# A change to a kernel

A Trainium2 kernel in Tile for eight cores. Each change is traced through the code before it is run; then its result is given, and at the end why.

## The inputs

From the reference program:

~~~python
kernel_name = 'mk_metaformer_d1_conv_nchw256_95ed28'
~~~

The reference program's inputs, by name, type and shape, before any split over the cores:

~~~text
x: bfloat16 [1, 256, 96, 96]
L0_conv_Wq: bfloat16 [256, 256]
L0_conv_bq: bfloat16 [256]
L0_conv_Wk: bfloat16 [256, 256]
L0_conv_bk: bfloat16 [256]
L0_conv_Wv: bfloat16 [256, 256]
L0_conv_bv: bfloat16 [256]
L0_ffn_attention_mask: bfloat16 [8, 1, 1, 4096]
L0_ffn_wr: bfloat16 [256, 1]
L0_ffn_br: bfloat16 [1]
L0_ffn_w1: bfloat16 [256, 1024]
L0_ffn_b1: bfloat16 [1024]
L0_ffn_w2: bfloat16 [1024, 256]
L0_ffn_b2: bfloat16 [256]
~~~

## The kernel

This version passes the check below.

~~~python
import contextlib
import numpy as np
import ml_dtypes
from concourse import mybir, bass
from concourse.libnrt import PhysicalAddress, get_fabric
from concourse.replica_groups import logical_to_physical_core_id
BF = mybir.dt.bfloat16
F32 = mybir.dt.float32
F16 = mybir.dt.float16
ALU = mybir.AluOpType
ACTF = mybir.ActivationFunctionType
AX = mybir.AxisListType
ET = mybir.EngineType
C, H, W = 256, 96, 96
NT = 1152
KSEL = 4607
NF = 23
def input_shard_spec():
    return {}
def _freqs():
    paired = [(0, 0), (0, 1), (1, 0), (1, 1), (1, -1)]
    single = [(-2, l) for l in (-2, -1, 0, 1)] + [(k, -2) for k in (-1, 0, 1)]
    return paired, single
def _bases():
    paired, single = _freqs()
    ana = np.zeros((8, 9, 128, NF), np.float64)
    syn = np.zeros((8, NF, 2, NT), np.float64)
    for r in range(8):
        h = np.concatenate([np.repeat(32 * t + 4 * r + np.arange(4), 96) for t in range(3)])
        w = np.tile(np.arange(96), 12)
        j = 0
        for (k, l) in paired + single:
            th = 2 * np.pi * ((k * h + l * w) % 96) / 96.0
            cs, sn = np.cos(th), np.sin(th)
            is_single = (k, l) in single
            m = 1.0 if (is_single or (k, l) == (0, 0)) else 2.0
            ana[r, :, :, j] = cs.reshape(9, 128)
            syn[r, j, 0] = m * cs
            if is_single:
                syn[r, j, 1] = sn
            j += 1
            if (k, l) == (0, 0):
                continue
            ana[r, :, :, j] = sn.reshape(9, 128)
            syn[r, j, 0] = m * sn
            if is_single:
                syn[r, j, 1] = -cs
            j += 1
        assert j == NF
    b = ml_dtypes.bfloat16
    return ana.transpose(0, 2, 1, 3).astype(b).copy(), syn.astype(b).copy()
def _root_of(arm):
    base = arm.logical - arm.logical % 8
    z = PhysicalAddress.from_phys(logical_to_physical_core_id(base, arm.node_id_4), node_id=arm.node_id_4)
    mask = get_fabric().get_dma_mask(arm.pa.rid, int(arm.pa.se_id), z.rid, int(z.se_id))
    return z, mask
def kernel(tc, ins, outs):
    nc = tc.nc
    x, out = ins["x"], outs[0]
    pre, ffn = "L0_conv_", "L0_ffn_"
    v, a, g, pe = nc.vector, nc.scalar, nc.gpsimd, nc.tensor
    ana_np, syn_np = _bases()
    ana_d = nc.inline_tensor(ana_np, name="ana_basis")
    syn_d = nc.inline_tensor(syn_np, name="syn_basis")
    id_d = nc.inline_tensor(np.eye(128).astype(ml_dtypes.bfloat16), name="ident")
    pcol_d = nc.inline_tensor(np.arange(128, dtype=np.float32).reshape(128, 1).copy(), name="pcol")
    with (
        tc.sbuf_pool(name="sb", bufs=1) as sb,
        tc.sbuf_pool(name="wk", bufs=3) as wk,
        tc.psum_pool(name="psC", bufs=1) as psC,
        tc.tile_pool(name="dr", bufs=1, space=bass.MemoryType.DRAM) as dr,
        tc.manual_schedule(engines={ET.PE, ET.Activation, ET.DVE, ET.Pool, ET.SP}),
    ):
        stack = contextlib.ExitStack()
        upper = contextlib.ExitStack()
        psA = stack.enter_context(tc.psum_pool(name="psA", bufs=2))
        psB = upper.enter_context(tc.psum_pool(name="psB", bufs=3))
        def pA(name="pa"):
            return psA.tile([128, 2, 512], F32, name=name, tag="A")
        def fill(ap, n):
            for _ in range(n):
                pe.matmul(ap, ones[:], ones[:, 0:1].to_broadcast([128, ap.shape[-1]]), start=True, stop=True)
        def pB(shape, dt=F32, name="pb"):
            return psB.tile(shape, dt, name=name, tag="B")
        def pC(shape, dt=F32, name="pc"):
            return psC.tile(shape, dt, name=name, tag="C")
        def recip_b(dst, src):
            with nc.allow_low_precision(reason="the factor multiplies bf16 data"):
                v.reciprocal(dst, src)
        ident = sb.tile([128, 128], BF, name="ident")
        a.dma_start(out=ident[:], in_=id_d[:])
        wv_n = sb.tile([128, 2, 256], BF, name="wv_n")
        wq_n = sb.tile([128, 2, 256], BF, name="wq_n")
        ones = sb.tile([128, 128], BF, name="ones")
        v.memset(ones[:], 1.0)
        mcol = sb.tile([128, 1], BF, name="mcol")
        v.memset(mcol[:], 1.0 / 256)
        eps1 = sb.tile([128, 1], F32, name="eps1")
        v.memset(eps1[:], 1e-6)
        eps2 = sb.tile([128, 1], F32, name="eps2")
        v.memset(eps2[:], 1e-5)
        m1025 = sb.tile([128, 1], F32, name="m1025")
        v.memset(m1025[:], -1025.0)
        bq_p = sb.tile([1, 261], BF, name="bq_p")
        bq3 = sb.tile([128, 768], BF, name="bq3")
        g.memset(bq3[:], 0.0)
        g.memset(bq3[32:33, :], 1.0)
        fc = sb.tile([128, 2, 128], BF, name="fc")
        g.memset(fc[:], 0.0)
        cmo = sb.tile([128, 128], BF, name="cmo")
        v.memset(cmo[:], -1.0 / 256)
        warm = sb.tile([128, 1], F32, name="warm")
        a.activation(warm[:], eps1[:], ACTF.Sqrt)
        xc = sb.tile([128, 2, 3, 384], BF, name="xc")
        xv = x[0].rearrange("(q p) (t h) w -> p q t (h w)", p=128, t=3)
        ana = sb.tile([128, 9, NF], BF, name="ana")
        syn = sb.tile([128, 2, 3, 384], BF, name="syn")
        v.memset(syn[:], 0.0)
        for arm in tc.SwitchCoreId([ET.SP], n=128):
            r = arm.logical % 8
            for t in range(3):
                nc.sync.dma_start(out=xc[:, :, t, :], in_=xv[:, :, t, r * 384:(r + 1) * 384])
        nc.sync.dma_start(out=wv_n[:], in_=ins[pre + "Wv"].rearrange("(q p) c -> p q c", p=128))
        nc.sync.dma_start(out=wq_n[:], in_=ins[pre + "Wq"].rearrange("(q p) c -> p q c", p=128))
        for arm in tc.SwitchCoreId([ET.SP], n=128):
            r = arm.logical % 8
            nc.sync.dma_start(out=ana[:], in_=ana_d[r])
            nc.sync.dma_start(out=syn[0:NF], in_=syn_d[r].rearrange("p j (t f) -> p j t f", t=3))
        rows = sb.tile([14, 128], BF, name="rows")
        nc.sync.dma_start(out=rows[0:8, :], in_=ins[ffn + "b1"].rearrange("(m p) -> m p", p=128))
        nc.sync.dma_start(out=rows[8:10, :], in_=ins[ffn + "b2"].rearrange("(m p) -> m p", p=128))
        nc.sync.dma_start(out=rows[10:12, :], in_=ins[ffn + "wr"].rearrange("(m p) o -> m (p o)", p=128))
        nc.sync.dma_start(out=rows[12:14, :], in_=ins[pre + "bv"].rearrange("(m p) -> m p", p=128))
        w1 = sb.tile([128, 2, 1024], BF, name="w1")
        nc.sync.dma_start(out=w1[:], in_=ins[ffn + "w1"].rearrange("(q p) n -> p q n", p=128))
        nc.sync.dma_start(out=bq_p[0:1, 3:259], in_=ins[pre + "bq"].rearrange("(o n) -> o n", o=1))
        br_b = sb.tile([128, 1], BF, name="br_b")
        nc.sync.dma_start(out=br_b[:], in_=ins[ffn + "br"].rearrange("(o n) -> o n", o=1).to_broadcast([128, 1]))
        pcol = sb.tile([128, 1], F32, name="pcol")
        nc.sync.dma_start(out=pcol[:], in_=pcol_d[:])
        w2 = sb.tile([128, 8, 256], BF, name="w2")
        nc.sync.dma_start(out=w2[:], in_=ins[ffn + "w2"].rearrange("(m p) n -> p m n", p=128))
        mmall = sb.tile([128, 8, 3, 4], F32, name="mmall")
        fall = sb.tile([128, 8, 2, NF], F32, name="fall")
        call = [sb.tile([128, 8, 2 if i == 0 else 1], F32, name=f"call{i}") for i in range(3)]
        big = [sb.tile([128, 7, 384], BF, name=f"big{n}") for n in range(6)]
        with tc.collective(
            replica_groups=[list(range(8))],
            shared_outs=[mmall[:], fall[:], *[c_[:] for c_ in call], *[b_[:] for b_ in big]],
            sems=14,
        ) as cc:
            sems = cc.sems
            cmd = sb.tile([128, 128], BF, name="cmd")
            v.tensor_scalar(cmd[:], ident[:], -1.0 / 256, None, ALU.add)
            identh = sb.tile([128, 128], F16, name="identh")
            v.tensor_copy(identh[:], ident[:])
            pwm = pB([128, 512], name="pwm")
            fill(pwm[:], 7)
            def transposes(src):
                pt = psA.tile([128, 2, 256], BF, name="pt", tag="A")
                for qc in range(2):
                    for qo in range(2):
                        pe.transpose(pt[:, qc, qo * 128:(qo + 1) * 128], src[:, qo, qc * 128:(qc + 1) * 128], ident[:])
                return pt
            def filler(n):
                fill(psA.tile([128, 512], F32, name="pwm", tag="A")[:], n)
            wqt = sb.tile([128, 2, 261], BF, name="wqt")
            wvt = sb.tile([128, 2, 256], BF, name="wvt")
            wvc = sb.tile([128, 2, 256], BF, name="wvc")
            def center(dst, srcs):
                for qo in range(2):
                    for qi in range(2):
                        pe.matmul(dst(qo), (cmd if qo == qi else cmo)[:], srcs(qi), start=(qi == 0), stop=(qi == 1))
            mm = sb.tile([128, 3, 4], F32, name="mm")
            aab = sb.tile([128, 2, 3, 384], F16, name="aab")
            st1 = sb.tile([128, 9, 2], F32, name="st1")
            m2 = sb.tile([128, 9], F32, name="m2")
            rstd1 = sb.tile([128, 9], BF, name="rstd1")
            rb = sb.tile([128, 3, 384], BF, name="rb")
            xn = sb.tile([128, 2, 3, 384], BF, name="xn")
            xsq = [wk.tile([128, 2, 384], BF, name="xsq") for _ in range(3)]
            ax = [wk.tile([128, 2, 384], BF, name="ax") for _ in range(3)]
            pst = pC([128, 9, 2], name="pst")
            prb = [None] * 3
            def xm_abs(t, n=0):
                xm = pA("xm")
                fill(xm[:, 0, :], n)
                center(lambda q: xm[:, q, 0:384], lambda q: xc[:, q, t, :])
                return xm
            def sums(t):
                for j in range(3):
                    for k, s_ in enumerate((xc[:, :, t, :], xsq[t][:])):
                        for qi in range(2):
                            pe.matmul(pst[:, 3 * t + j, k:k + 1], s_[:, qi, j * 128:(j + 1) * 128], mcol[:], start=(qi == 0), stop=(qi == 1))
            def var(sl, i):
                if i == 0:
                    v.tensor_copy(st1[:, sl, 0], pst[:, sl, 0])
                elif i == 1:
                    v.tensor_tensor(m2[:, sl], st1[:, sl, 0], st1[:, sl, 0], ALU.mult)
                else:
                    v.tensor_tensor(m2[:, sl], pst[:, sl, 1], m2[:, sl], ALU.subtract)
                    a.activation(m2[:, sl], m2[:, sl], ACTF.Sqrt, bias=eps1[:])
            def inv_sqrt(dst, src, eps):
                a.activation(src, src, ACTF.Sqrt, bias=eps[:])
                recip_b(dst, src)
            def bcast(col, dst, idx):
                for n, i in enumerate(idx):
                    pe.transpose(dst[:, n * 128:(n + 1) * 128], col[:, i:i + 1].to_broadcast([128, 128]), ident[:])
            def rstd_rows(t):
                prb[t] = pB([128, 384], BF, name="prb")
                bcast(rstd1, prb[t], [3 * t + j for j in range(3)])
            def extremes(t, q, k, e=v):
                s_ = wk.tile([128, 384], F16, name="scr")
                if k == 0:
                    e.tensor_scalar(s_[:], aab[:, q, t, :], 1.0 / 255, 0.0, ALU.mult, ALU.max, accum_out=mm[:, t, q:q + 1])
                else:
                    e.tensor_scalar(s_[:], aab[:, q, t, :], -1.0, -60000.0, ALU.mult, ALU.max, accum_out=mm[:, t, 2 + q:3 + q])
            def scaled(t):
                v.tensor_tensor(aab[:, :, t, :], ax[t][:], prb[t][:].rearrange("p (o f) -> p o f", o=1).to_broadcast([128, 2, 384]), ALU.mult)
            def scaled_q(t, q):
                v.tensor_tensor(aab[:, q, t, :], ax[t][:, q, :], prb[t][:], ALU.mult)
            vc = sb.tile([128, 2, 3, 384], BF, name="vc")
            def value(t):
                for qo in range(2):
                    late = (t, qo) == (2, 1)
                    pv = (psA if late else psB).tile([128, 384], F32, name="pv", tag="A" if late else "B")
                    for qi in range(2):
                        pe.matmul(pv[:], wvc[:, qi, qo * 128:(qo + 1) * 128], xn[:, qi, t, :], start=(qi == 0), stop=(qi == 1))
                    a.activation(vc[:, qo, t, :], pv[:], ACTF.Identity, bias=cols[:, 12 + qo:13 + qo])
            w1c = sb.tile([128, 2, 1024], BF, name="w1c")
            def center_w1(n, copy):
                pw1 = pA("pw1")
                center(lambda q: pw1[:, q, :], lambda q: w1[:, q, n * 512:(n + 1) * 512])
                copy(w1c[:, :, n * 512:(n + 1) * 512], pw1[:])
            s0_, s12 = slice(0, 3), slice(3, 9)
            v.tensor_tensor(xsq[0][:], xc[:, :, 0, :], xc[:, :, 0, :], ALU.mult)
            sums(0)
            v.tensor_tensor(xsq[1][:], xc[:, :, 1, :], xc[:, :, 1, :], ALU.mult)
            xm0 = xm_abs(0)
            for i in range(3):
                var(s0_, i)
            a.activation(ax[0][:, 0, :], xm0[:, 0, 0:384], ACTF.Abs)
            a.activation(ax[0][:, 1, :], xm0[:, 1, 0:384], ACTF.Abs)
            recip_b(rstd1[:, s0_], m2[:, s0_])
            v.tensor_tensor(xsq[2][:], xc[:, :, 2, :], xc[:, :, 2, :], ALU.mult)
            sums(1)
            rstd_rows(0)
            sums(2)
            xm1 = xm_abs(1)
            scaled_q(0, 0)
            var(s12, 0)
            extremes(0, 0, 0)
            var(s12, 1)
            extremes(0, 0, 1)
            var(s12, 2)
            scaled_q(0, 1)
            extremes(0, 1, 0)
            recip_b(rstd1[:, s12], m2[:, s12])
            xm2 = xm_abs(2, 3)
            rstd_rows(1)
            rstd_rows(2)
            a.activation(ax[1][:], xm1[:, :, 0:384], ACTF.Abs)
            a.activation(ax[2][:], xm2[:, :, 0:384], ACTF.Abs)
            a.copy(rb[:, 0, :], prb[0][:])
            extremes(0, 1, 1)
            for t in (1, 2):
                scaled(t)
                for q in range(2):
                    extremes(t, q, 0)
                    extremes(t, q, 1)
            pt_v = transposes(wv_n)
            a.copy(wvt[:], pt_v[:])
            pt_q = transposes(wq_n)
            a.copy(wqt[:, :, 3:259], pt_q[:])
            pw = psA.tile([128, 14], BF, name="pw", tag="A")
            pe.transpose(pw[:], rows[:], ident[0:14, 0:14])
            cols = sb.tile([128, 14], F32, name="cols")
            a.copy(cols[:], pw[:])
            a.copy(rb[:, 1, :], prb[1][:])
            pv_ = psA.tile([128, 2, 256], F32, name="pvc", tag="A")
            fill(pv_[:, 0, :], 3)
            center(lambda q: pv_[:, q, :], lambda q: wvt[:, q, :])
            a.copy(wvc[:], pv_[:])
            a.copy(rb[:, 2, :], prb[2][:])
            center_w1(0, a.copy)
            g.tensor_tensor(xn[:, :, 0, :], xc[:, :, 0, :], rb[:, 0:1, :].to_broadcast([128, 2, 384]), ALU.mult)
            value(0)
            center_w1(1, a.copy)
            i0 = cc.remote_dma_broadcast_einops(mmall[:].rearrange("p r t k -> p r (t k)"), mm[:].rearrange("p t k -> p (t k)"), remote_sem=sems[0], repeat="R p f -> S p R f")
            cc.wait_inc(sems[0], i0, acquire=[mmall[:]])
            for t in (1, 2):
                g.tensor_tensor(xn[:, :, t, :], xc[:, :, t, :], rb[:, t:t + 1, :].to_broadcast([128, 2, 384]), ALU.mult)
            g.tensor_copy(wqt[:, :, 0:3], wqt[:, :, 256:259])
            g.tensor_copy(wqt[:, :, 259:261], wqt[:, :, 3:5])
            g.tensor_copy(bq_p[0:1, 0:3], bq_p[0:1, 256:259])
            g.tensor_copy(bq_p[0:1, 259:261], bq_p[0:1, 3:5])
            for t, o0 in enumerate((3, 0, 5)):
                g.tensor_copy(bq3[0:1, t * 256:(t + 1) * 256], bq_p[0:1, o0:o0 + 256])
            wrb = sb.tile([128, 2], BF, name="wrb")
            g.tensor_copy(wrb[:], cols[:, 10:12])
            mx = sb.tile([128, 4], F32, name="mx")
            v.tensor_reduce(mx[:], mmall[:].rearrange("p r t k -> p k (r t)"), axis=AX.X, op=ALU.max)
            sc = sb.tile([128, 2], F32, name="sc")
            bi = sb.tile([128, 2], F32, name="bi")
            v.scalar_tensor_tensor(sc[:], mx[:, 2:4], 1.0 / 255, mx[:, 0:2], ALU.mult, ALU.add)
            v.reciprocal(sc[:], sc[:])
            for q in range(2):
                v.tensor_scalar(bi[:, q:q + 1], mx[:, 2 + q:3 + q], sc[:, q:q + 1], 1024.5 + 1.0 / 4096, ALU.mult, ALU.add)
            qh = sb.tile([128, 2, 3, 384], F16, name="qh")
            qt = sb.tile([128, 9, 256], BF, name="qt")
            pf = pA("pf")
            pq, pq_all = [None] * 3, [None] * 3
            def quant(t):
                for q in range(2):
                    v.tensor_scalar(qh[:, q, t, :], aab[:, q, t, :], sc[:, q:q + 1], bi[:, q:q + 1], ALU.mult, ALU.add)
                if t < 2:
                    whole = pB([128, 3, 256], F16, name="pq")
                    pq[t] = [whole[:, j, :] for j in range(3)]
                    pq_all[t] = whole
                else:
                    one = psA.tile([128, 256], F16, name="pq1", tag="A")
                    two = pB([128, 2, 256], F16, name="pq2")
                    pq[t] = [one[:], two[:, 0, :], two[:, 1, :]]
                    pq_all[t] = (one, two)
                for q in range(2):
                    for j in range(3):
                        pe.transpose(pq[t][j][:, q * 128:(q + 1) * 128], qh[:, q, t, j * 128:(j + 1) * 128], identh[:])
            def unbias(t, on_act, src, j0, n):
                dst = qt[:, 3 * t + j0:3 * t + j0 + n, :]
                if on_act:
                    a.activation(dst, src, ACTF.Identity, bias=m1025[:])
                else:
                    v.tensor_scalar(dst, src, -1025.0, None, ALU.add)
            def dft(t):
                for i in range(3 * t, 3 * t + 3):
                    for q in range(2):
                        pe.matmul(pf[:, q, 0:NF], qt[:, i, q * 128:(q + 1) * 128], ana[:, i, :], start=(i == 0), stop=(i == 8))
            quant(0)
            unbias(0, True, pq_all[0][:], 0, 3)
            quant(1)
            quant(2)
            unbias(1, False, pq_all[1][:], 0, 3)
            dft(0)
            unbias(2, True, pq_all[2][0][:].rearrange("p (o c) -> p o c", o=1), 0, 1)
            unbias(2, False, pq_all[2][1][:], 1, 2)
            dft(1)
            dft(2)
            fl = sb.tile([128, 2, NF], F32, name="fl")
            v.tensor_copy(fl[:], pf[:, :, 0:NF])
            i1 = cc.remote_dma_broadcast_einops(fall[:].rearrange("p r q f -> p r (q f)"), fl[:].rearrange("p q f -> p (q f)"), remote_sem=sems[1], repeat="R p f -> S p R f")
            cc.wait_inc(sems[1], i1, acquire=[fall[:]])
            value(1)
            value(2)
            wsq = sb.tile([128, 2], BF, name="wsq")
            g.tensor_tensor(wsq[:], cols[:, 10:12], cols[:, 10:12], ALU.mult)
            pbd = pC([128, 4], name="pbd")
            for q in range(2):
                pe.matmul(pbd[:, 0:1], ones[:], wsq[:, q:q + 1], start=(q == 0), stop=(q == 1))
            center(lambda q: pbd[:, 1 + q:2 + q], lambda q: wrb[:, q:q + 1])
            nrm = sb.tile([128, 1], F32, name="nrm")
            a.activation(nrm[:], pbd[:, 0:1], ACTF.Sqrt)
            wrc = sb.tile([128, 2], BF, name="wrc")
            a.copy(wrc[:], pbd[:, 1:3])
            brf = sb.tile([128, 1], F32, name="brf")
            g.tensor_copy(brf[:], br_b[:])
            brn = sb.tile([128, 1], F32, name="brn")
            a.activation(brn[:], brf[:], ACTF.Abs)
            bound = sb.tile([128, 1], F32, name="bound")
            g.tensor_scalar(bound[:], nrm[:], 16.5, brn[:], ALU.mult, ALU.add)
            step = sb.tile([128, 3], F32, name="step")
            off = sb.tile([128, 4], F32, name="off")
            g.memset(off[:], 0.0)
            for i in range(3):
                g.tensor_scalar(step[:, i:i + 1], bound[:], 2.0 / 128 ** (i + 1), 1e-30, ALU.mult, ALU.add)
                g.tensor_tensor(off[:, i:i + 1], step[:, i:i + 1], pcol[:], ALU.mult)
            base = sb.tile([128, 1], F32, name="lo0")
            g.tensor_scalar(base[:], bound[:], -1.0, None, ALU.mult)
            thr = sb.tile([128, 1], F32, name="thr0")
            g.tensor_tensor(thr[:], base[:], off[:, 0:1], ALU.add)
            thrb = sb.tile([128, 1], F32, name="thrb")
            g.tensor_tensor(thrb[:], thr[:], brf[:], ALU.subtract)
            lom = sb.tile([128, 1], F32, name="lom0")
            g.tensor_tensor(lom[:], base[:], step[:, 0:1], ALU.subtract)
            bse = sb.tile([128, 1], F32, name="bse0")
            g.tensor_tensor(bse[:], lom[:], off[:, 1:2], ALU.add)
            st = {"lo": base, "thr": thr, "lom": lom, "bse": bse}
            fs = sb.tile([128, 2, NF], BF, name="fs")
            with nc.allow_low_precision(reason="eight terms summed in float32, rounded once"):
                v.tensor_reduce(fs[:].rearrange("p q f -> p (q f)"), fall[:].rearrange("p r q f -> p (q f) r"), axis=AX.X, op=ALU.add)
            pfc = psA.tile([NF, 2, 128], BF, name="pfc", tag="A")
            for q in range(2):
                pe.transpose(pfc[:, q, :], fs[:, q, :], ident[:])
            v.tensor_scalar(fc[0:NF], pfc[:], 1.0 / (H * W), None, ALU.mult)
            fq = sb.tile([128, 2, 3, 384], BF, name="fq")
            x1 = sb.tile([128, 2, 3, 384], BF, name="x1")
            xs = sb.tile([128, 2, 3, 384], BF, name="xs")
            mk = sb.tile([128, 3, 8], BF, name="mk")
            mkx = sb.tile([128, 3, 17, 8], BF, name="mkx")
            v2 = sb.tile([128, 9], F32, name="v2")
            rm = sb.tile([128, 18], BF, name="rm")
            rstd2, mr2 = rm[:, 0:9], rm[:, 9:18]
            w16 = sb.tile([128, 9], F16, name="w16")
            sq, s2 = {}, {}
            def js(j):
                return slice(j * 128, (j + 1) * 128)
            upper.close()
            psQ = upper.enter_context(tc.psum_pool(name="psQ", bufs=1))
            psB = upper.enter_context(tc.psum_pool(name="psM", bufs=1))
            def parts(j, q):
                pri = pA("pri")
                for k in range(2):
                    pe.matmul(pri[:, k, 0:384].rearrange("p (t f) -> p t f", t=3), fc[:, q, :], syn[:, k, :, js(j)], start=True, stop=True)
                sq[j, q] = wk.tile([128, 2, 384], BF, name="sq", bufs=4)
                a.activation(sq[j, q][:], pri[:, :, 0:384], ACTF.Square)
            def magnitude(j, q):
                if j < 1:
                    pm = wk.tile([128, 384], BF, name="sqs", bufs=2)
                    v.tensor_tensor(pm[:], sq[j, q][:, 0, :], sq[j, q][:, 1, :], ALU.add)
                else:
                    pm = (pC if (j, q) in ((1, 0), (2, 1)) else pB)([128, 384], name="pma")
                    for k in range(2):
                        pe.matmul(pm[:], ident[:], sq[j, q][:, k, :], start=(k == 0), stop=(k == 1))
                a.activation(fq[:, q, :, js(j)], pm[:].rearrange("p (t f) -> p t f", t=3), ACTF.Sqrt)
            pQs = {}
            def query_tile(j):
                pQs[j] = (psA if j == 2 else psQ).tile([128, 2, 512], F32, name="pQ", tag="A" if j == 2 else "Q")[:].rearrange("p a b -> p (a b)")
            def query_bias(j):
                if j not in pQs:
                    query_tile(j)
                pe.matmul(pQs[j][:, 0:512], ones[:], bq3[:, 0:512], start=True, stop=False)
                pe.matmul(pQs[j][:, 512:768], ones[:], bq3[:, 512:768], start=True, stop=False)
            def query(j):
                pQ = pQs[j]
                for q in range(2):
                    for t in (0, 2, 1):
                        o0 = (3, 0, 5)[t]
                        pe.matmul(pQ[:, t * 256:(t + 1) * 256], fq[:, q, t, js(j)], wqt[:, q, o0:o0 + 256], start=False, stop=(q == 1 and t != 0))
                v.tensor_reduce(mk[:, j, :], pQ[:, 0:768].rearrange("p (a b) -> p b a", b=8), axis=AX.X, op=ALU.max)
                v.tensor_copy(mkx[:, j], mk[:, j:j + 1, :].to_broadcast([128, 17, 8]))
            vms = {}
            def first_a(j):
                pm = (pC if j == 0 else pB)([128, 384], BF, name="pm")
                for t in range(3):
                    s0 = (0, 3, 6)[t]
                    pe.transpose(pm[:, js(t)], mkx[:, j].rearrange("p a b -> p (a b)")[:, s0:s0 + 128], ident[:])
                vms[j] = wk.tile([128, 2, 3, 128], BF, name="vm")
                for q in range(2):
                    v.tensor_tensor(vms[j][:, q], vc[:, q, :, js(j)], pm[:].rearrange("p (t f) -> p t f", t=3), ALU.mult)
            def first_b(j):
                vm = vms[j]
                if j < 2:
                    v.tensor_tensor(x1[:, :, :, js(j)], vm[:], xc[:, :, :, js(j)], ALU.add)
                else:
                    for q in range(2):
                        v.tensor_tensor(x1[:, q, :, js(j)], vm[:, q], xc[:, q, :, js(j)], ALU.add)
                s2[j] = wk.tile([128, 2, 3, 128], BF, name="s2")
                if j == 0:
                    g.tensor_tensor(s2[j][:], x1[:, :, :, js(j)], x1[:, :, :, js(j)], ALU.mult)
                elif j == 1:
                    a.activation(s2[j][:], x1[:, :, :, js(j)], ACTF.Square)
                else:
                    a.activation(s2[j][:, 0], x1[:, 0, :, js(j)], ACTF.Square)
                    v.tensor_tensor(s2[j][:, 1], x1[:, 1, :, js(j)], x1[:, 1, :, js(j)], ALU.mult)
            def filler2(n):
                fill(psQ.tile([128, 2, 512], F32, name="pwm", tag="Q")[:, 0, :], n)
            def sums_k(j, k):
                for t in range(3):
                    for q in range(2):
                        src = s2[j][:, q, t, :] if k == 1 else x1[:, q, t, js(j)]
                        col = wrc[:, q:q + 1] if k == 2 else mcol[:]
                        dst = psk[k][:, 3 * t + j:3 * t + j + 1]
                        pe.matmul(dst, src, col, start=(q == 0), stop=(q == 1))
            query_tile(0)
            fill(pQs[0][:, 0:512], 2)
            parts(0, 0)
            parts(0, 1)
            magnitude(0, 0)
            magnitude(0, 1)
            fill(pQs[0][:, 0:512], 1)
            query_bias(0)
            parts(1, 0)
            parts(1, 1)
            query(0)
            magnitude(1, 0)
            parts(2, 0)
            magnitude(1, 1)
            parts(2, 1)
            first_a(0)
            query_bias(1)
            query(1)
            first_b(0)
            magnitude(2, 0)
            magnitude(2, 1)
            query_bias(2)
            first_a(1)
            warm2 = sb.tile([128, 1], F32, name="warm2")
            query(2)
            first_b(1)
            pst2 = psA.tile([128, 9], F32, name="pst2", tag="A")
            psq = psA.tile([128, 9], F32, name="psq", tag="A")
            psr = pC([128, 9], name="psr")
            psk = (pst2, psq, psr)
            sums_k(0, 0)
            sums_k(0, 2)
            warm2 = sb.tile([128, 1], F32, name="warm2")
            st2 = sb.tile([128, 9], F32, name="st2")
            filler2(4)
            first_a(2)
            sums_k(1, 0)
            sums_k(0, 1)
            sums_k(1, 2)
            first_b(2)
            filler2(2)
            sums_k(1, 1)
            filler2(1)
            sums_k(2, 0)
            a.activation(v2[:], pst2[:], ACTF.Square)
            a.copy(st2[:], pst2[:])
            sums_k(2, 1)
            v.tensor_tensor(v2[:], psq[:], v2[:], ALU.subtract)
            sums_k(2, 2)
            inv_sqrt(rstd2, v2[:], eps2)
            a.activation(warm2[:], v2[:, 0:1], ACTF.Gelu_apprx_tanh)
            v.tensor_tensor(w16[:], psr[:], rstd2, ALU.mult)
            v.tensor_tensor(mr2, st2[:], rstd2, ALU.mult)
            filler2(3)
            wb = sb.tile([128, 3, 384], F16, name="wb")
            wsb = sb.tile([128, 3, 384], F32, name="wsb")
            rc = sb.tile([128, 2, 3, 384], BF, name="rc")
            x1s = sb.tile([128, 2, 3, 384], BF, name="x1s")
            upper.close()
            stack.close()
            psB = stack.enter_context(tc.psum_pool(name="psF", bufs=3))
            psY = stack.enter_context(tc.psum_pool(name="psY", bufs=4))
            bk = [psY.tile([128, 2, 384], F16 if n < 2 else BF, name=f"bk{n}", tag="Y") for n in range(3)]
            late = sb.tile([128, 4, 384], BF, name="late")
            def second(t, p_):
                if t == 0:
                    for q in range(2):
                        v.tensor_tensor(xs[:, q, t, :], x1[:, q, t, :], p_, ALU.mult)
                else:
                    v.tensor_tensor(xs[:, :, t, :], x1[:, :, t, :], p_.rearrange("p (o f) -> p o f", o=1).to_broadcast([128, 2, 384]), ALU.mult)
            def cols3(t):
                return [3 * t + j for j in range(3)]
            cnt0 = sb.tile([128, 2], F32, name="cnt0")
            def wrow():
                for t in range(3):
                    dst = wps(t)
                    for j in range(3):
                        pe.transpose(dst[:, js(j)], w16[:, 3 * t + j:3 * t + j + 1].to_broadcast([128, 128]), identh[:])
            def wps(t):
                return bk[0][:, t, :] if t < 2 else bk[1][:, 0, :]
            def wcount(k):
                scr2 = wk.tile([128, 1152], F16, name="scr2")
                src = bk[0][:].rearrange("p t f -> p (t f)") if k == 0 else wps(2)
                v.tensor_scalar(scr2[:, 0:768 - 384 * k], src, thrb[:], 0.0, ALU.is_ge, ALU.add, accum_out=cnt0[:, k:k + 1])
            def wcopy(k):
                if k == 0:
                    v.tensor_scalar(wb[:, 0:2, :], bk[0][:], brf[:], None, ALU.add)
                else:
                    v.tensor_scalar(wb[:, 2, :], wps(2), brf[:], None, ALU.add)
            def count(i):
                if i == 0:
                    cnt = cnt0
                else:
                    scr2 = wk.tile([128, 1152], F16, name="scr2")
                    cnt = sb.tile([128, 1], F32, name=f"cnt{i}")
                    v.tensor_scalar(scr2[:], wb[:].rearrange("p t f -> p (t f)"), st["thr"][:], 0.0, ALU.is_ge, ALU.add, accum_out=cnt[:])
                    narrow_lo(i - 1)
                ii = cc.remote_dma_broadcast_einops(call[i][:], cnt[:], remote_sem=sems[2 + i], repeat="R p f -> S p R f")
                cc.wait_inc(sems[2 + i], ii, acquire=[call[i][:]])
                if i == 0:
                    return
                st["lom"] = sb.tile([128, 1], F32, name=f"lom{i}")
                v.tensor_tensor(st["lom"][:], st["lo"][:], step[:, i:i + 1], ALU.subtract)
                st["bse"] = sb.tile([128, 1], F32, name=f"bse{i}")
                v.tensor_tensor(st["bse"][:], st["lom"][:], off[:, i + 1:i + 2], ALU.add)
            def narrow(i, between=None):
                tot = sb.tile([128, 1], F32, name=f"tot{i}")
                v.tensor_reduce(tot[:], call[i][:].rearrange("p r o -> p (r o)"), axis=AX.X, op=ALU.add)
                ind = sb.tile([128, 1], BF, name=f"ind{i}")
                v.tensor_scalar(ind[:], tot[:], float(KSEL), None, ALU.is_ge)
                pn = pC([128, 1], name="pn")
                pe.matmul(pn[:], ones[:], ind[:], start=True, stop=True)
                if between:
                    between()
                st["thr"] = sb.tile([128, 1], F32, name=f"thr{i + 1}")
                v.tensor_scalar(st["thr"][:], pn[:], step[:, i:i + 1], st["bse"][:], ALU.mult, ALU.add)
                st["pn"] = pn
            def narrow_lo(i):
                if i < 2:
                    pn = st["pn"]
                    st["lo"] = sb.tile([128, 1], F32, name=f"lo{i + 1}")
                    v.tensor_scalar(st["lo"][:], pn[:], step[:, i:i + 1], st["lom"][:], ALU.mult, ALU.add)
            def resid_a(t):
                g.tensor_tensor(x1s[:, :, t, :], x1[:, :, t, :], xs[:, :, t, :], ALU.add)
            def resid_b(t):
                v.tensor_tensor(rc[:, :, t, :], x1s[:, :, t, :], late[:, 1 + t:2 + t, :].to_broadcast([128, 2, 384]), ALU.subtract)
            ov = out[0].rearrange("(q p) h w -> p q (h w)", p=128)
            ywl = {}
            def before(t, q):
                ywl[t, q] = wk.tile([128, 384], BF, name="ywp")
                v.scalar_tensor_tensor(ywl[t, q][:], yl[t, q][:], cols[:, 8 + q:9 + q], wb[:, t, :], ALU.add, ALU.mult)
            def finish(t, q):
                yw = wk.tile([128, 384], BF, name="yw")
                if (t, q) in ywl:
                    v.scalar_tensor_tensor(yw[:], wb[:, t, :], st["thr"][:], ywl[t, q][:], ALU.is_ge, ALU.mult)
                else:
                    v.scalar_tensor_tensor(yw[:], yl[t, q][:], cols[:, 8 + q:9 + q], wsb[:, t, :], ALU.add, ALU.mult)
                res = sb.tile([128, 384], BF, name=f"res{t}{q}")
                v.tensor_tensor(res[:], yw[:], rc[:, q, t, :], ALU.add)
                n = 2 * t + q
                parts_ = [(0, 64, 11 if n == 0 else 12), (64, 128, 5 + n)] if n in (0, 5) else [(0, 64, 13), (64, 128, 9)] if n == 4 else [(0, 128, 5 + n)]
                for arm in tc.SwitchCoreId([ET.Pool], n=128):
                    z, mask = _root_of(arm)
                    r = arm.logical % 8
                    for p0, p1, k in parts_:
                        if r == 0:
                            cc.wait_inc(sems[k], 80, acquire=[big[n][p0:p1]])
                        else:
                            cc.remote_dma(big[n][p0:p1, r - 1, :], res[p0:p1], remote_sem=sems[k], pid=z.pnc, routing_id=z.rid, dma_engine_mask=mask)
                o0 = t * 3072
                for arm in tc.SwitchCoreId([ET.SP], n=128):
                    if arm.logical % 8 == 0:
                        nc.sync.dma_start(out=ov[:, q, o0:o0 + 384], in_=res[:])
                        for p0, p1, _ in parts_:
                            nc.sync.dma_start(out=ov[p0:p1, q, o0 + 384:o0 + 3072], in_=big[n][p0:p1].rearrange("p r f -> p (r f)"))
            def select(t):
                v.scalar_tensor_tensor(wsb[:, t, :], wb[:, t, :], st["thr"][:], wb[:, t, :], ALU.is_ge, ALU.mult)
            prb2 = pB([128, 384], BF, name="prb2")
            bcast(rstd2, prb2, cols3(0))
            second(0, prb2[:])
            wrow()
            prow = pC([12, 128], BF, name="prow")
            pe.transpose(prow[:], rm[:, 6:18], ident[:])
            rowb = sb.tile([12, 128], BF, name="rowb")
            rowd = dr.tile([12, 128], BF, name="rowd")
            wcount(0)
            wcount(1)
            wcopy(0)
            wcopy(1)
            count(0)
            resid_a(0)
            def rows_late():
                a.copy(rowb[:], prow[:])
                nc.sync.dma_start(out=rowd[:], in_=rowb[:])
                nc.sync.dma_start(out=late[:].rearrange("p k f -> p (k f)"), in_=rowd[:].flatten().rearrange("(o n) -> o n", o=1).to_broadcast([128, 1536]))
                bcast(rstd2, bk[2][:, 0, :], cols3(1))
            hooks = {
                (0, 1): rows_late,
                (0, 4): lambda: (narrow(0), count(1), second(1, bk[2][:, 0, :]), resid_a(1)),
                (0, 8): lambda: (narrow(1), count(2), second(2, late[:, 0, :]), resid_b(0)),
                (1, 3): lambda: (narrow(2, lambda: before(0, 0)), finish(0, 0), select(0), finish(0, 1), select(1), resid_a(2)),
                (1, 8): lambda: resid_b(1),
                (2, 0): lambda: (finish(1, 0), finish(1, 1)),
                (2, 2): lambda: (select(2), resid_b(2)),
            }
            hsl, yl = {}, {}
            def up(t, m):
                if m == 0:
                    hsl[t] = sb.tile([128, 8, 384], BF, name="hs", tag="hs", bufs=2)
                ph = pB([128, 384], name="ph")
                for q in range(2):
                    pe.matmul(ph[:], w1c[:, q, m * 128:(m + 1) * 128], xs[:, q, t, :], start=(q == 0), stop=(q == 1))
                a.activation(hsl[t][:, m, :], ph[:], ACTF.Gelu_apprx_tanh, bias=cols[:, m:m + 1])
            def down(t, m, q):
                if m == 0:
                    yl[t, q] = psY.tile([128, 384], F32, name="y", tag="Y")
                pe.matmul(yl[t, q][:], w2[:, m, q * 128:(q + 1) * 128], hsl[t][:, m, :], start=(m == 0), stop=(m == 7))
            def at(t, m):
                if (t, m) in hooks:
                    hooks[t, m]()
            for t in range(3):
                for m in range(8):
                    at(t, m)
                    up(t, m)
                    if m >= 2:
                        down(t, m - 2, 0)
                    if m >= 6 and t < 2:
                        down(t, m - 6, 1)
                at(t, 8)
                if t < 2:
                    for m, q in ((2, 1), (3, 1), (6, 0), (4, 1), (7, 0), (5, 1), (6, 1), (7, 1)):
                        down(t, m, q)
            for m, q in ((6, 0), (0, 1), (1, 1), (7, 0)):
                down(2, m, q)
            finish(2, 0)
            for m in range(2, 8):
                down(2, m, 1)
            finish(2, 1)
            stack.close()
~~~

## The check

Each version is built for the chip and then run in the instruction-level simulator with its race detector on. The run must end, and the outputs must be finite and agree with the reference within bounds. A version can fail by a data race, a semaphore race, a deadlock, NaN or inf, wrong values, a read of memory that it has not written, or a refusal by the build. The simulator fills memory that was never written with NaN and refuses most reads of bytes that still belong to an earlier tile. Tile gives a tile its slot at its first write; tiles of one tag take their slots in the order in which the code first writes them, while other ready work may be reordered; a deadlock over slots is found when the kernel is built.

## Change 1, to the kernel above

~~~diff
--- before.py
+++ after.py
@@ -126,6 +126,7 @@
             r = arm.logical % 8
             nc.sync.dma_start(out=ana[:], in_=ana_d[r])
             nc.sync.dma_start(out=syn[0:NF], in_=syn_d[r].rearrange("p j (t f) -> p j t f", t=3))
+        nc.sync.dma_start(out=bq_p[0:1, 3:259], in_=ins[pre + "bq"].rearrange("(o n) -> o n", o=1))
         rows = sb.tile([14, 128], BF, name="rows")
         nc.sync.dma_start(out=rows[0:8, :], in_=ins[ffn + "b1"].rearrange("(m p) -> m p", p=128))
         nc.sync.dma_start(out=rows[8:10, :], in_=ins[ffn + "b2"].rearrange("(m p) -> m p", p=128))
@@ -133,7 +134,6 @@
         nc.sync.dma_start(out=rows[12:14, :], in_=ins[pre + "bv"].rearrange("(m p) -> m p", p=128))
         w1 = sb.tile([128, 2, 1024], BF, name="w1")
         nc.sync.dma_start(out=w1[:], in_=ins[ffn + "w1"].rearrange("(q p) n -> p q n", p=128))
-        nc.sync.dma_start(out=bq_p[0:1, 3:259], in_=ins[pre + "bq"].rearrange("(o n) -> o n", o=1))
         br_b = sb.tile([128, 1], BF, name="br_b")
         nc.sync.dma_start(out=br_b[:], in_=ins[ffn + "br"].rearrange("(o n) -> o n", o=1).to_broadcast([128, 1]))
         pcol = sb.tile([128, 1], F32, name="pcol")
@@ -167,8 +167,8 @@
             wqt = sb.tile([128, 2, 261], BF, name="wqt")
             wvt = sb.tile([128, 2, 256], BF, name="wvt")
             wvc = sb.tile([128, 2, 256], BF, name="wvc")
-            def center(dst, srcs):
-                for qo in range(2):
+            def center(dst, srcs, halves=(0, 1)):
+                for qo in halves:
                     for qi in range(2):
                         pe.matmul(dst(qo), (cmd if qo == qi else cmo)[:], srcs(qi), start=(qi == 0), stop=(qi == 1))
             mm = sb.tile([128, 3, 4], F32, name="mm")
@@ -210,7 +210,7 @@
                 prb[t] = pB([128, 384], BF, name="prb")
                 bcast(rstd1, prb[t], [3 * t + j for j in range(3)])
             def extremes(t, q, k, e=v):
-                s_ = wk.tile([128, 384], F16, name="scr")
+                s_ = wk.tile([128, 384], F16, name="scr" if e is v else "scrg")
                 if k == 0:
                     e.tensor_scalar(s_[:], aab[:, q, t, :], 1.0 / 255, 0.0, ALU.mult, ALU.max, accum_out=mm[:, t, q:q + 1])
                 else:
@@ -228,10 +228,6 @@
                         pe.matmul(pv[:], wvc[:, qi, qo * 128:(qo + 1) * 128], xn[:, qi, t, :], start=(qi == 0), stop=(qi == 1))
                     a.activation(vc[:, qo, t, :], pv[:], ACTF.Identity, bias=cols[:, 12 + qo:13 + qo])
             w1c = sb.tile([128, 2, 1024], BF, name="w1c")
-            def center_w1(n, copy):
-                pw1 = pA("pw1")
-                center(lambda q: pw1[:, q, :], lambda q: w1[:, q, n * 512:(n + 1) * 512])
-                copy(w1c[:, :, n * 512:(n + 1) * 512], pw1[:])
             s0_, s12 = slice(0, 3), slice(3, 9)
             v.tensor_tensor(xsq[0][:], xc[:, :, 0, :], xc[:, :, 0, :], ALU.mult)
             sums(0)
@@ -263,11 +259,19 @@
             a.activation(ax[2][:], xm2[:, :, 0:384], ACTF.Abs)
             a.copy(rb[:, 0, :], prb[0][:])
             extremes(0, 1, 1)
-            for t in (1, 2):
-                scaled(t)
-                for q in range(2):
-                    extremes(t, q, 0)
-                    extremes(t, q, 1)
+            g.tensor_copy(bq_p[0:1, 0:3], bq_p[0:1, 256:259])
+            g.tensor_copy(bq_p[0:1, 259:261], bq_p[0:1, 3:5])
+            for t, o0 in enumerate((3, 0, 5)):
+                g.tensor_copy(bq3[0:1, t * 256:(t + 1) * 256], bq_p[0:1, o0:o0 + 256])
+            scaled(1)
+            scaled(2)
+            extremes(1, 0, 0, g)
+            extremes(1, 0, 1, g)
+            extremes(1, 1, 0, g)
+            extremes(1, 1, 1)
+            for q in range(2):
+                extremes(2, q, 0)
+                extremes(2, q, 1)
             pt_v = transposes(wv_n)
             a.copy(wvt[:], pt_v[:])
             pt_q = transposes(wq_n)
@@ -282,20 +286,14 @@
             center(lambda q: pv_[:, q, :], lambda q: wvt[:, q, :])
             a.copy(wvc[:], pv_[:])
             a.copy(rb[:, 2, :], prb[2][:])
-            center_w1(0, a.copy)
-            g.tensor_tensor(xn[:, :, 0, :], xc[:, :, 0, :], rb[:, 0:1, :].to_broadcast([128, 2, 384]), ALU.mult)
-            value(0)
-            center_w1(1, a.copy)
             i0 = cc.remote_dma_broadcast_einops(mmall[:].rearrange("p r t k -> p r (t k)"), mm[:].rearrange("p t k -> p (t k)"), remote_sem=sems[0], repeat="R p f -> S p R f")
             cc.wait_inc(sems[0], i0, acquire=[mmall[:]])
-            for t in (1, 2):
-                g.tensor_tensor(xn[:, :, t, :], xc[:, :, t, :], rb[:, t:t + 1, :].to_broadcast([128, 2, 384]), ALU.mult)
+            def normalised(t, e):
+                e.tensor_tensor(xn[:, :, t, :], xc[:, :, t, :], rb[:, t:t + 1, :].to_broadcast([128, 2, 384]), ALU.mult)
+            normalised(0, g)
+            normalised(1, g)
             g.tensor_copy(wqt[:, :, 0:3], wqt[:, :, 256:259])
             g.tensor_copy(wqt[:, :, 259:261], wqt[:, :, 3:5])
-            g.tensor_copy(bq_p[0:1, 0:3], bq_p[0:1, 256:259])
-            g.tensor_copy(bq_p[0:1, 259:261], bq_p[0:1, 3:5])
-            for t, o0 in enumerate((3, 0, 5)):
-                g.tensor_copy(bq3[0:1, t * 256:(t + 1) * 256], bq_p[0:1, o0:o0 + 256])
             wrb = sb.tile([128, 2], BF, name="wrb")
             g.tensor_copy(wrb[:], cols[:, 10:12])
             mx = sb.tile([128, 4], F32, name="mx")
@@ -312,7 +310,10 @@
             pq, pq_all = [None] * 3, [None] * 3
             def quant(t):
                 for q in range(2):
-                    v.tensor_scalar(qh[:, q, t, :], aab[:, q, t, :], sc[:, q:q + 1], bi[:, q:q + 1], ALU.mult, ALU.add)
+                    if t == 2:
+                        a.activation(qh[:, q, t, :], aab[:, q, t, :], ACTF.Identity, scale=sc[:, q:q + 1], bias=bi[:, q:q + 1])
+                    else:
+                        v.tensor_scalar(qh[:, q, t, :], aab[:, q, t, :], sc[:, q:q + 1], bi[:, q:q + 1], ALU.mult, ALU.add)
                 if t < 2:
                     whole = pB([128, 3, 256], F16, name="pq")
                     pq[t] = [whole[:, j, :] for j in range(3)]
@@ -336,19 +337,25 @@
                     for q in range(2):
                         pe.matmul(pf[:, q, 0:NF], qt[:, i, q * 128:(q + 1) * 128], ana[:, i, :], start=(i == 0), stop=(i == 8))
             quant(0)
+            quant(2)
             unbias(0, True, pq_all[0][:], 0, 3)
             quant(1)
-            quant(2)
+            unbias(2, True, pq_all[2][0][:].rearrange("p (o c) -> p o c", o=1), 0, 1)
             unbias(1, False, pq_all[1][:], 0, 3)
+            unbias(2, False, pq_all[2][1][:], 1, 2)
             dft(0)
-            unbias(2, True, pq_all[2][0][:].rearrange("p (o c) -> p o c", o=1), 0, 1)
-            unbias(2, False, pq_all[2][1][:], 1, 2)
+            value(0)
             dft(1)
             dft(2)
             fl = sb.tile([128, 2, NF], F32, name="fl")
             v.tensor_copy(fl[:], pf[:, :, 0:NF])
             i1 = cc.remote_dma_broadcast_einops(fall[:].rearrange("p r q f -> p r (q f)"), fl[:].rearrange("p q f -> p (q f)"), remote_sem=sems[1], repeat="R p f -> S p R f")
             cc.wait_inc(sems[1], i1, acquire=[fall[:]])
+            normalised(2, v)
+            for q in range(2):
+                pw1 = pB([128, 512], name="pw1b")
+                center(lambda q_: pw1[:], lambda q_: w1[:, q_, 512:1024], (q,))
+                a.copy(w1c[:, q, 512:1024], pw1[:])
             value(1)
             value(2)
             wsq = sb.tile([128, 2], BF, name="wsq")
@@ -496,6 +503,9 @@
             warm2 = sb.tile([128, 1], F32, name="warm2")
             query(2)
             first_b(1)
+            pw1 = psQ.tile([128, 2, 512], F32, name="pw1", tag="Q")
+            center(lambda q: pw1[:, q, :], lambda q: w1[:, q, 0:512])
+            a.copy(w1c[:, :, 0:512], pw1[:])
             pst2 = psA.tile([128, 9], F32, name="pst2", tag="A")
             psq = psA.tile([128, 9], F32, name="psq", tag="A")
             psr = pC([128, 9], name="psr")
@@ -504,7 +514,6 @@
             sums_k(0, 2)
             warm2 = sb.tile([128, 1], F32, name="warm2")
             st2 = sb.tile([128, 9], F32, name="st2")
-            filler2(4)
             first_a(2)
             sums_k(1, 0)
             sums_k(0, 1)
~~~

### Trace

1. Hunks in order.
- The `bq_p[0:1, 3:259]` load moves ahead of the `rows` loads on the SP queue.
- `center` gains `halves=(0, 1)`.
- `extremes` uses tag "scrg" when `e` is not `v`.
- `center_w1` is removed.
- The `bq_p`/`bq3` copies move up on Pool. Three `extremes` calls of t=1 go to Pool, writing `mm[:, 1, 0]`, `mm[:, 1, 2]` and `mm[:, 1, 1]`.
- `value(0)` and the normalisations of `xn` move. `normalised(2, v)` runs on VectorE.
- `quant(2)` scales on ScalarE, and the calls become quant 0, 2, 1.
- The upper half of `w1c` is built in two tag-B tiles "pw1b", the lower half in one `psQ` tag-Q tile. `filler2(4)` goes.

2. The moved bias load. Could Pool copy `bq_p` too early? `g.tensor_copy(bq_p[0:1, 0:3], bq_p[0:1, 256:259])` reads what the DMA writes, on the same tile, and Tile inserts that semaphore. The DMA is issued before the collective opens and waits for nothing on Pool. `bq3` is first zeroed by `g.memset(bq3[:], 0.0)`, and row 32 is set to one. The three copies then fill 0:256, 256:512 and 512:768 of row 0 from offsets 3, 0 and 5; 5+256=261 is the width. All 261 columns are written: 3:259 by the DMA, 0:3 and 259:261 by the copies.

3. Pool `extremes`. The operands `aab` (F16), `s_` (F16) and `mm` (F32) all lie in SBUF, so the Trainium skill's ban on PSUM for GpSimd is not touched. Is `accum_out` allowed on Pool? The Trainium skill describes the accumulator for VectorE and does not say whether Pool's `tensor_scalar` has one. The printed helper takes an engine, `e=v`, but no printed call of the passing version uses another. This remains open as a risk of refusal. On coverage: t=0 fills all four columns on VectorE; t=1 gets 0, 2 and 1 from Pool and 3 from VectorE; t=2 gets all four from VectorE. That makes twelve columns, as many as `mm` has. The scratch tag adds 3×384×2 = 2304 bytes, which is small.

4. Does Pool reach the broadcast `i0` without a cycle? Its queue is: bias copies, three `extremes`, `i0`, the wait on `sems[0]`, `normalised(0, g)`, `normalised(1, g)`, the `wqt` copies and `wrb`. The `extremes` need `scaled(1)`, which VectorE executes after `rstd_rows(1)`. None of these needs anything that Pool does later. `rb[:, 0:2]`, `wqt` and `cols` come from ScalarE copies issued earlier. Every core sends before it waits, so `sems[0]` is met as before. No increment or wait count changes.

5. Tag B has three slots, one bank each. First writes run: `pwm` slot 0, `prb0` 1, `prb1` 2, `prb2` 0, then `pq`(0) 1, `pq2` 2, `pq`(1) 0, then `pv` twice for `value(0)`, `pw1b` twice, `pv` twice for `value(1)`, and one for `value(2)`. `pq`(0) needs `prb0` released: its readers are both `scaled_q(0, ...)` and `a.copy(rb[:, 0, :], ...)`, all earlier. `pq2` needs `prb1`, read by `scaled(1)` and the `rb[:, 1]` copy; `pq`(1) needs `prb2`, read by `scaled(2)` and the `rb[:, 2]` copy. All of these precede.

6. Does the middle of that list cycle? PE's queue is quant 0 transposes, quant 2, quant 1, `dft(0)`, `value(0)`, `dft(1)`, `dft(2)`. The first `pv` takes the slot of `pq`(0), freed by `unbias(0, True, ...)` on ScalarE. The second takes that of `pq`(1), freed by `unbias(1, False, ...)` on VectorE, which needs only quant 1's transposes; PE issued those before `value(0)`. ScalarE's queue is the two `qh` activations, `unbias(0)`, `unbias(2)` of `one`, then the `vc` activations; none ahead of the `vc` activations waits for `dft`. `xn[:, :, 0]` comes from Pool before `i1`, so PE cannot be held by a Pool that waits for `fl`. No cycle appears.

7. Tag A has two slots of two banks. The order is `xm0`, `xm1`, `xm2`, `pt_v`, `pt_q`, `pw`, `pvc`, then `pq1`, `pf`, the late `pv`, `pfc`. `pf = pA("pf")` is called before `pq1`, but its first write is `dft(0)`, after `quant(2)`. `pq1` needs `pw` free (the `cols` copy) and `pf` needs `pvc` free (the `wvc` copy). The late `pv` takes the slot of `pq1`, freed by `unbias`. `value(0)` now falls between `dft(0)` and `dft(1)` while `pf` accumulates: might its `start=True` clear `pf`'s bits? By the Trainium skill's PSUM page, `first_mm` clears only the bank of its output, and `pv` is in a tag-B bank. `pf`'s two halves each have a bank of their own, so the sums survive.

8. ScalarE quantisation: `a.activation(qh..., ACTF.Identity, scale=sc[:, q:q + 1], bias=bi[:, q:q + 1])`. The Trainium skill's ScalarE page gives func(scale·in+bias) with per-partition pointer operands, in fp32. The output near 1024 to 1280 rounds to F16, where the spacing is 1, as on VectorE. One fused rounding instead of two shifts about 1e-5 against the 1/4096 guard, so at most rare one-level flips follow. `sc` and `bi` are written by VectorE before `quant(0)`.

9. `normalised(2, v)` follows the `fl` copy on VectorE and precedes `value(2)`. Its inputs `xc` and `rb[:, 2:3]` are SBUF tiles starting at partition 0, so no quadrant mismatch arises. `xn` thus gets t=0 and 1 on Pool and t=2 here.

10. `w1c`. For q=0, `halves=(0,)` gives qo=0: `cmd` with `w1[:, 0, 512:1024]`, start, then `cmo` with `w1[:, 1, ...]`, stop. For q=1 it is `cmo`, then `cmd`. The lambda is called at once, so the rebinding of `pw1` does no harm. [128,512] F32 is 2048 bytes, one bank. Both slots are emptied by ScalarE copies before `value(1)` needs them, and `upper.close()` comes later.

11. The lower half: `pw1` in tag Q, one slot of 2 banks. The order is `pQ0`, `pQ1`, `pw1`, `pwm` of `filler2(2)`; `pQ2` is in `psA`. `pQ1` is freed by the `tensor_reduce` of `query(1)`. `pw1` is freed by `a.copy(w1c[:, :, 0:512], ...)`, behind the Square of `first_b(1)`, which needs only VectorE's `x1`. PE reaches `filler2(2)` after issuing the centring, so that wait ends. The first reader of `w1c` is `up(0, 0)`, after both halves.

12. The removed `filler2(4)` wrote scratch nobody read. `center_w1` has no caller left. `value(0)` reads `cols` and `wvc`, both written before.

13. Weighing. Slots, coverage, order and the quantiser close on printed lines. The riskiest new access is Pool's `tensor_scalar` with `accum_out`, whose result is ordered by the read of `mm` in `i0`; its legality is not closed by any printed line, and a refusal there would come first. The forecast is a pass with that reserve.

Verdict before the run: it passes the check (chance of passing: 77 in 100).

### Result

The version was refused by the build.

~~~text
AssertionError: tensor_scalar on nc.gpsimd: accum_out (TensorScalarCacheReduce) is a Vector-engine-only form (neuron-cc: NCC_IBIR766); use nc.vector.tensor_scalar
~~~

## Trying a fix

Step 3 raised this risk: the message refuses `accum_out` on `nc.gpsimd.tensor_scalar` as a Vector-engine-only form, NCC_IBIR766. Three calls pass `g`: `extremes(1, 0, 0, g)`, `extremes(1, 0, 1, g)`, `extremes(1, 1, 0, g)`. They need VectorE; other `accum_out` calls already use `v`.

~~~diff
--- before.py
+++ after.py
@@ -266,7 +266,7 @@
             scaled(1)
             scaled(2)
-            extremes(1, 0, 0, g)
-            extremes(1, 0, 1, g)
-            extremes(1, 1, 0, g)
+            extremes(1, 0, 0)
+            extremes(1, 0, 1)
+            extremes(1, 1, 0)
             extremes(1, 1, 1)
             for q in range(2):
~~~

The three calls take the default `e=v`, the engine the message names, and the twelve columns of `mm` are still written once each before `i0` sends them. Tag `scr` keeps three slots, used only by VectorE, and `scrg` is never made. The remaining risk is a second refusal or fault hidden by this one, above all in the ScalarE quantisation with a pointer `scale` or in the reordered PSUM slots; both close on the printed lines. Chance of passing: 87 in 100.

The patched version passed the check.

The run confirms that the three calls were the only refusal and that the rest of change 1 passes with them on VectorE; the patched version was not run on a chip. The patch cures the fault for the check and gives up the part of the change that moved three reductions to Pool. No call now passes `e`, so the helper's parameter and its tag choice of "scrg" could go.

## Why change 1 failed

`tensor_scalar` with `accum_out` is a form of the Vector engine only; the rule comes from the message. In the kernel before the change the same helper stood with `e=v`, but every printed call left `e` at its default. So the form never reached `nc.gpsimd`, and it was the `g` argument, not the helper, that broke the rule.

On a chip. The build refuses this version, so no program exists and nothing reaches a chip.

The trace in hindsight. Step 3 reached the place and left it as "a risk of refusal". Step 13 then forecast a pass although a refusal there would come first. A warning was at hand: every accumulating call of the passing kernel runs on `v`.

Step 4 lists "the wait on `sems[0]`" in Pool's queue. `cc.wait_inc` executes nothing there; later accesses to `mmall` wait.

Step 8's 1e-5 is too small. From 1024 to 2048 the float32 spacing is 2^-13, about 1.2e-4, so a fused rounding can move the sum by one such step, half of the 1/4096 offset. The patched version keeps this activation and passed the check.

Step 10 says that both "pw1b" slots are emptied before `value(1)` needs them, but `value(1)` needs only one of them. Of tag B's three slots `value(1)` takes the one that no "pw1b" tile holds and that of the first "pw1b" tile; the second's goes to `value(2)`.

To carry over. When a change passes a different engine to a helper, check every keyword of the instruction it issues, `accum_out` in particular, for that engine; a question left open about a build rule should weigh on the forecast.
